# A change to a kernel

A Trainium2 kernel in raw Bass. Each change is traced through the code before it is run; then its result is given, and at the end why.

## The inputs

The reference program's inputs, by name, type and shape:

~~~text
x: float32 [16, 256, 1024]
ctx_2048: float32 [16, 256, 1024]
L0_attn_w_q: float32 [1024, 1024]
L0_attn_w_k: float32 [1024, 1024]
L0_attn_w_v: float32 [1024, 1024]
L0_attn_w_o: float32 [1024, 1024]
L0_ffn_A: float32 [8, 64, 1024]
L0_ffn_B: float32 [8, 1024, 64]
L0_ffn_Wr: float32 [8, 1024]
L0_ffn_br: float32 [8]
~~~

## The kernel

This version passes the check below. Parts that the changes do not touch are left out, as marked.

~~~python
from contextlib import ExitStack
import numpy as np
import concourse.bass as bass
from concourse import mybir
F32 = mybir.dt.float32
F16 = mybir.dt.float16
U32 = mybir.dt.uint32
I16 = mybir.dt.int16
MANTISSA, ONE_BITS = 0x007FFFFF, 0x3F800000
BF16 = mybir.dt.bfloat16
ALU = mybir.AluOpType
ACT = mybir.ActivationFunctionType
AX = mybir.AxisListType
P = 128
NB = 16
T = 256
NT = T // P
D = 1024
DT = D // P
H = 16
HD = D // H
NPAIR = H // 2
# ... lines 23 to 71 left out
def masked_scores(dve, scores, least, bank, mask, scale, done):
    for n, cols, hidden in ((0, slice(0, P), mask[:, P:2 * P]), (1, slice(P, 3 * P), mask[:])):
        dve.tensor_tensor_reduce(scores[:, cols], bank[:, cols], hidden, scale, NO_SCORE,
                                 ALU.add, ALU.min, least[:, n:n + 1]).then_inc(done, 1)
def exponentials(act, prob, least, sums=None):
    for n, cols in enumerate((slice(0, P), slice(P, 3 * P))):
        last = act.activation(prob[:, cols], prob[:, cols], ACT.Exp, scale=-1.0,
# ... lines 79 to 89 left out
def program(nc, x, ctx, w_q, w_k, w_v, w_o, A, B, Wr, br, rope_cos, rope_sin, out):
    scratch = nc.dram_tensor("after_self_attention", (NB, T, D), F32, kind="Internal").ap()
    queries = nc.dram_tensor("queries", (NB, NT, P, 2 * D), F16, kind="Internal").ap()
# ... lines 93 to 111 left out
def second_half_inputs(nc, st, name, between):
    def sb(what, shape, dt=F32):
        return st.enter_context(nc.sbuf_tensor(f"{what}_{name}", shape, dt))
    kept = [sb("aT", [P, 2, DT, ER], F16), sb("bT", [P, 2, ERT, D], F16), sb("kv", [P, NT, D]),
# ... lines 116 to 119 left out
def self_attention(nc, consts, banks, mats, rope_cos, rope_sin, x, scratch, queries,
# ... lines 121 to 129 left out
    aT, bT, kv, rT, bias, rank_of, kT, qT0, v2, a_in, b_in, r_in = begun
# ... lines 131 to 135 left out
    v = sb("v", [P, 2, NT, H, HD + 1], F16)
# ... lines 137 to 178 left out
    x_t = x.rearrange("b (n p) d -> (b n) p d", p=P)
    scr_t = scratch.rearrange("b (n p) d -> (b n) p d", p=P)
    q_t = queries.rearrange("b n p d -> (b n) p d")
# ... lines 182 to 207 left out
    def staged(n):
# ... lines 209 to 212 left out
        return (stage0, stage1)[slot(n)][:], count[:], sign[:], rows[:]
    def slot(n):
# ... lines 215 to 261 left out
    with st:
# ... lines 263 to 307 left out
        s_ready = sem("s_ready")
# ... lines 309 to 341 left out
        def weights_loaded(n):
            if n < NQKV:
                return w_in[n % NS], 16 * (n // NS + 1)
            return wo_in[slot(n)], 16 * len([k for k in range(NQKV, n + 1) if slot(k) == slot(n)])
# ... lines 346 to 365 left out
        def _(sp):
# ... lines 367 to 375 left out
            def load_first():
                sp.wait_ge(j_ready, ready(("qk", GP - 1, 0)))
                sp.dma_start(kv[:], ctx[0].rearrange("(n p) d -> p n d", p=P)).then_inc(kv_in, 16)
# ... lines 379 to 406 left out
            def load_x(m):
                sp.wait_ge(x_lo, split[before(("x", m))] + 1)
                sp.dma_start(xin[:], x_t[m]).then_inc(x_in, 16)
# ... lines 410 to 423 left out
            def store_queries(m):
                sp.wait_ge(*transposed(("q", m)))
                sp.dma_start(q_t[m], q2T[:].rearrange("p a q -> p (a q)")).then_inc(q_out, 16)
            def load_sum(m):
# ... lines 428 to 430 left out
                sp.dma_start(tile(("q", m)), x_t[m]).then_inc(sum_loaded(m)[0], 16)
# ... lines 432 to 462 left out
            for m in range(NT):
                sp.dma_start(tile(("x", m)), x_t[m]).then_inc(x_first[m], 16)
# ... lines 465 to 509 left out
        def _(pe):
# ... lines 511 to 535 left out
            def scores(g):
# ... lines 537 to 539 left out
                causal_scores(pe, ps_s, lambda i, r, n: qk[r, i, 0, bass.ts(n, P)],
                              lambda i, r: qk[r, i, 1], s_ready)
# ... lines 542 to 575 left out
            def expert_transposes(c):
# ... lines 577 to 595 left out
                else:
                    if c == NX:
                        pe.wait_ge(kv_in, 16)
                    for a in range(2):
                        for n in range(NT):
                            last = pe.transpose(to[:, bass.ts(a * NT + n, P)],
                                                kv[:, n, bass.ts(2 * (c - NX) + a, P)], ident[:])
# ... lines 603 to 623 left out
        def _(act):
# ... lines 625 to 642 left out
            def high_first_values(n):
                if n == 0:
                    act.wait_ge(kv_in, 16)
                act.activation(v2[:, 0, n, 0], kv[:, n], ACT.Copy).then_inc(first_hi, 1)
# ... lines 647 to 651 left out
            def high_values(c):
# ... lines 653 to 656 left out
                act.activation(v[:, 0, j // 2, bass.ts(j % 2, H // 2), 0:HD],
# ... lines 658 to 724 left out
        def _(pool):
# ... lines 726 to 728 left out
            def low_first_values(n):
                pool.wait_ge(first_hi, n + 1)
                pool.tensor_tensor(v2[:, 0, n, 1], kv[:, n], v2[:, 0, n, 0], ALU.subtract)
# ... lines 732 to 792 left out
        def _(dve):
# ... lines 794 to 859 left out
            def low_values(c):
                b, j = c[1], c[2]
                heads = bass.ts(j % 2, H // 2)
# ... lines 863 to 882 left out
            def maxima(g):
                for e in range(2):
                    dve.wait_ge(s_ready, 2 * g + e + 1)
# ... lines 886 to 889 left out
            def rotated(g):
# ... lines 891 to 900 left out
                if g > 0:
                    dve.wait_ge(s_ready, 2 * g)
# ... lines 903 to 954 left out
def second_half(nc, consts, banks, scratch, queries, ctx, begun, left, yT_last, out):
# ... lines 956 to 966 left out
    x_t = scratch.rearrange("b (n p) d -> b p n d", p=P)
    q_t = queries.rearrange("b n p d -> b p n d")
    ctx_t = ctx.rearrange("b (n p) d -> b p n d", p=P)
    out_t = out.rearrange("b (n p) d -> b p n d", p=P)
# ... lines 971 to 1007 left out
    with st:
        aT, bT, kv, rT, bias, rank_of, kT, qT0, v = begun[0:9]
        qT1, x1, x2_0, hg = second_half_inputs(
            nc, st, "kept", (("qT1", [P, NT, 2 * D], F16), ("x1", [P, 2, NT, D]),
                             ("x2_0", [P, NT, D]), ("hg", [P, NT, ER])))[9:]
        qT = [qT0, qT1]
# ... lines 1014 to 1024 left out
        mv = sb("mv2", [P, NT, 2])
        rstd = sb("rstd2", [P, NT])
        nothing = sb("nothing2", [P, 1])
        minus_mean = sb("minus_mean", [P, NT])
        offset = sb("offset", [P, NT])
        minus_half = sb("minus_half2", [P, NT])
        logit = sb("logit", [P, NT, E])
        top = sb("top", [P, NT])
        gap = sb("gap", [P, NT, E])
        gexp = sb("gexp", [P, NT, E])
        rank = sb("rank", [P, NT, E])
        best = sb("best", [P, NT])
        total = sb("total", [P, NT])
        weight = sb("weight", [P, NT])
        onehot = sb("onehot", [P, NT, E])
        gate = sb("gate", [P, NT, E])
        x2_1 = sb("x2_1", [P, NT, D])
        sb("unused", [P, 2 * D + 256])
        x3T = sb("x3T", [P, 2, DT, T], F16)
        x2 = [x2_0, x2_1, sb("x2_2", [P, NT, D])]
        hT = sb("hT", [P, 2, NT, ERT, P], F16)
        q_last = sb("q_last", [P, NT, D])
        qh_last = sb("qh_last", [P, NT, 2, D], F16)
        ctx_in, x1_in = sem("ctx_in"), sem("x1_in")
        kT_in = [sem(f"kT_in{k}") for k in range(2)]
        sums_out = sem("sums_out")
        out_ready = sem("out_ready")
        out_scaled = sem("out_scaled2")
        q_last_in = sem("q_last_in")
        q_stat = sem("q_stat")
        q_pow = sem("q_pow")
        q_norm = sem("q_norm")
        q_hi = sem("q_hi")
        q_lo = sem("q_lo")
        qT_in = [sem(f"qT_in{k}") for k in range(2)]
        out_done = [sem(f"out_done{k}") for k in range(3)]
        j_ready = sem("j_ready2")
        j_free = [sem(f"j_free2_{k}") for k in range(NBANK)]
        hi_done = sem("hi_done2")
        v_hi = sem("v_hi2")
        v_done = sem("v_done2")
        s_ready = sem("s_ready2")
        max_done = sem("max_done2")
        exp_done = sem("exp_done2")
        prob_hi = sem("prob_hi2")
        prob_lo = sem("prob_lo2")
        probT_in = [sem(f"probT_in2_{k}") for k in range(2)]
        o_ready = sem("o_ready2")
        recip_done = sem("recip_done2")
        y_done = sem("y_done2")
        x2_done = sem("x2_done")
        ln_stat = sem("ln_stat2")
        ln_pow = sem("ln_pow2")
        ln_done = sem("ln_done2")
        gate_done = sem("gate_done")
        gating = sem("gating")
        l_ready = sem("l_ready")
        l_read = sem("l_read")
        gap_exp = sem("gap_exp")
        zeroed = sem("zeroed2")
        block = st.enter_context(nc.Block())
        def bank(c):
            return ps_j[place[c] % NBANK]
        def ready(c):
            return len([o for o in order[:place[c] + 1] if o[0] != "o"])
        def freed(c):
            return j_free[place[c] % NBANK], place[c] // NBANK + 1
        def halves_done(c):
            return len([o for o in order[:place[c] + 1] if o[0] in "xt"])
        def transposed(g):
            return probT_in[g % 2], 16 * (g // 2 + 1)
        def keys_in(b):
            return kT_in[b % 2], 16 * NT * ((b + 1) // 2)
        @block.sync
        def _(sp):
            def transpose_probabilities(g):
                sp.wait_ge(prob_lo, g + 1)
                if g > 1:
                    sp.wait_ge(o_ready, g - 1)
                sp.dma_start_transpose(
# ... lines 1105 to 1121 stand in the diff
                                       qh_last[:, n].rearrange("p i d -> p (i d)")) \
                    .then_inc(q_last_in, 16)
            def store_sum(n):
                for j in (2 * n, 2 * n + 1):
                    sp.wait_ge(*freed(("o", NB - 1, j)))
                sp.dma_start(x_t[NB - 1][:, n], sums[n]).then_inc(sums_out, 16)
            def transpose_keys(b, n):
                sp.wait_ge(v_done, 2 * (b - 1) + n + 1)
                if b > 1:
                    sp.wait_ge(s_ready, H * (b - 1))
# ... lines 1132 to 1167 stand in the diff
                if place[c] >= NBANK:
                    pe.wait_ge(*freed(order[place[c] - NBANK]))
                return bank(c)
            def transposes(src, c):
                to = claim(c)
                for a in range(2):
                    for n in range(NT):
                        last = pe.transpose(to[:, bass.ts(a * NT + n, P)],
                                            src[:, n, bass.ts(2 * c[2] + a, P)], ident[:])
                last.then_inc(j_ready, 1)
            def scores(g):
                b, t = g // NPAIR, g % NPAIR
                slot = b % 2
# ... lines 1181 to 1187 stand in the diff
                    pe.wait_ge(max_done, 4 * g)
                causal_scores(pe, ps_s,
                              lambda i, r, n: qT[slot][r, n, bass.ts(DT * i + t, P)],
                              lambda i, r: kT[r, slot, i, t], s_ready)
            def weighted_sums(g):
                b, t = g // NPAIR, g % NPAIR
                if t == 0 and b > 0:
                    pe.wait_ge(v_done, 2 * b)
                if g > 0:
                    pe.wait_ge(y_done, g)
                pe.wait_ge(*transposed(g))
                for e in range(2):
                    last = weights_times_values(pe, ps_o[:, e],
                                                lambda i, k: probT[:, g % 2, e, i, k],
                                                v[:, b % 2].rearrange(
                                                    "p n i (h d) -> p i n h d", d=HD),
                                                2 * t + e, HD)
                last.then_inc(o_ready, 1)
            def logits(f):
                pe.wait_ge(*freed(("x", f, 3)))
                pe.wait_ge(y_done, min(NPAIR * (f + 2) - 1 - SUMS, GP))
                for n in range(NT):
                    last = split_product(pe, ps_l[:, n],
                                         lambda i, a: x3T[:, i, a, bass.ts(n, P)],
                                         lambda i, a: rT[:, i, a, :], DT)
                last.then_inc(l_ready, 1)
            def hidden(f, n, part):
                to = claim(("h", f, n)) if part is FIRST else bank(("h", f, n))
                last = split_product(pe, to[:], lambda i, a: x3T[:, i, a, bass.ts(n, P)],
                                     lambda i, a: aT[:, i, a, :], DT, part)
                if part is SECOND:
                    last.then_inc(j_ready, 1)
            def hidden_transposes(f, n):
                to = claim(("t", f, n))
                pe.wait_ge(*freed(("h", f, n)))
                for a in range(ERT):
                    last = pe.transpose(to[:, bass.ts(a, P)], hg[:, n, bass.ts(a, P)], ident[:])
                last.then_inc(j_ready, 1)
            def expert_out(f, j):
                n, half = j // 2, j % 2
                to = claim(("e", f, j))
                pe.wait_ge(*freed(("t", f, n)))
                split_product(pe, to[:], lambda i, a: hT[:, i, n, a, :],
                              lambda i, a: bT[:, i, a, bass.ts(half, BANK)], ERT) \
                    .then_inc(j_ready, 1)
            def out_projection(j, a):
                to = claim(("o", NB - 1, j)) if a == 0 else bank(("o", NB - 1, j))
                if (j, a) == (0, 0):
                    pe.wait_ge(yT_last, 16 * NT)
                last = split_product(pe, to[:], lambda i, a: yT[:, i, a, bass.ts(j // 2, P)],
                                     lambda i, a: woT[:, half_tile(i, a), bass.ts(j % 2, BANK)],
                                     DT, (a,), exact=1)
                if a == DT - 1:
                    last.then_inc(out_ready, 1)
            for g in range(GEND):
                if g < GP:
                    scores(g)
                if g % NPAIR == NPAIR - 1 and 0 <= g // NPAIR - 1 < NB:
                    logits(g // NPAIR - 1)
                if 0 <= g - SUMS < GP:
                    weighted_sums(g - SUMS)
                for j, a in out_parts.get(g, []):
                    out_projection(j, a)
                for kind, b, k, part in listed(EXTRA, g):
                    if kind == "x":
                        pe.wait_ge(ln_done, 2 * b + 2)
                        transposes(x3, ("x", b, k))
                    elif kind == "h":
                        hidden(b, k, part)
                    elif kind == "t":
                        hidden_transposes(b, k)
                    else:
                        expert_out(b, k)
        @block.scalar
        def _(act):
            def high(dst, c):
                act.wait_ge(j_ready, ready(c))
                act.activation(dst, bank(c)[:], ACT.Copy).then_inc(hi_done, 1)
            def pair(k):
                return slice(2 * k, 2 * k + 2)
            def high_of(c):
                kind, b, k = c
                if kind == "t":
# ... lines 1271 to 1277 stand in the diff
            def norm_apply(f, a):
                act.wait_ge(ln_pow, 2 * f + 2)
                if f > 0:
                    act.wait_ge(j_ready, ready(("x", f - 1, 3)))
                act.activation(x3[:, a, :], x2[f % 3][:, a, :], ACT.Identity,
                               scale=rstd[:, a:a + 1], bias=offset[:, a:a + 1]) \
                    .then_inc(ln_done, 1)
            def gate_exp(f):
                act.wait_ge(gating, 7 * f + 2)
                act.activation(gexp[:], gap[:], ACT.Exp).then_inc(gap_exp, 1)
            def probabilities(g):
                for e in range(2):
                    act.wait_ge(max_done, 4 * g + 2 * e + 2)
                    if g > SUMS:
                        act.wait_ge(recip_done, g - SUMS)
                    exponentials(act, prob[:, g % 2, e], negmax[:, g % 2, e],
                                 psums[:, g % (SUMS + 1), e]).then_inc(exp_done, 1)
                act.wait_ge(exp_done, 2 * g + 2)
                if g > 1:
                    act.wait_ge(*transposed(g - 2))
                act.activation(halves[:, g % 2, :, 0, :], prob[:, g % 2], ACT.Copy) \
                    .then_inc(prob_hi, 1)
            def high_last_queries(n):
                act.wait_ge(q_norm, n + 1)
                act.activation(qh_last[:, n, 0], q_last[:, n], ACT.Copy).then_inc(q_hi, 1)
            for g in range(GEND):
                r, s = g // NPAIR, g % NPAIR
                if s == 5 and 0 <= r - 1 < NB:
                    norm_apply(r - 1, 1)
                for c in listed(HIGH_AHEAD, g):
                    high(high_of(c), c)
                if g < GP:
                    probabilities(g)
                if r == NB - 2 and s >= NPAIR - NT:
                    high_last_queries(s - (NPAIR - NT))
                if s == 7 and 0 <= r - 1 < NB:
                    gate_exp(r - 1)
                if s == 4 and 0 <= r - 1 < NB:
                    norm_apply(r - 1, 0)
                if s in (3, 4) and r + 1 < NB:
                    values(r + 1, s - 3)
        @block.gpsimd
        def _(pool):
            def reciprocal_root(n):
                pool.wait_ge(ln_stat, 8 * n + 8)
                pool.tensor_tensor(rstd[:], rstd[:], minus_half[:], ALU.pow) \
                    .then_inc(ln_pow, 1)
                pool.wait_ge(ln_pow, 2 * n + 1)
                pool.tensor_tensor(offset[:], minus_mean[:], rstd[:], ALU.mult) \
                    .then_inc(ln_pow, 1)
            def values(b, n):
                pool.wait_ge(v_hi, 2 * b + n - 1)
                pool.tensor_tensor(v[:, b % 2, n, 1], kv[:, n], v[:, b % 2, n, 0],
                                   ALU.subtract).then_inc(v_done, 1)
# ... lines 1332 to 1338 stand in the diff
                                   x1[:, b % 2, :, pair], ALU.add).then_inc(x2_done, 1)
            def low_probabilities(g):
                pool.wait_ge(prob_hi, g + 1)
                pool.tensor_tensor(halves[:, g % 2, :, 1, :], prob[:, g % 2],
                                   halves[:, g % 2, :, 0, :], ALU.subtract).then_inc(prob_lo, 1)
            pool.memset(minus_half[:], -0.5).then_inc(zeroed, 1)
            for e in range(E):
                pool.memset(rank_of[:, e:e + 1], float(E - e)).then_inc(zeroed, 1)
            pool.wait_ge(zeroed, 1 + E)
            def last_root():
                pool.wait_ge(q_stat, 3 * NT + 1)
                pool.tensor_tensor(q_rstd[:], q_rstd[:], minus_half[:], ALU.pow) \
                    .then_inc(q_pow, 1)
            def low_last_queries(n):
                pool.wait_ge(q_hi, n + 1)
                pool.tensor_tensor(qh_last[:, n, 1], q_last[:, n], qh_last[:, n, 0],
                                   ALU.subtract).then_inc(q_lo, 1)
            for g in range(GEND):
                r, s = g // NPAIR, g % NPAIR
                if s == 4 and 0 <= r - 1 < NB:
                    reciprocal_root(r - 1)
                if r == NB - 2 and s == NPAIR - NT:
                    last_root()
                if 0 <= g - SUMS < GP:
                    residual(g - SUMS)
                if g < GP:
                    low_probabilities(g)
                if r == NB - 2 and s >= NPAIR - NT:
                    low_last_queries(s - (NPAIR - NT))
                if s in (3, 4) and r + 1 < NB:
                    values(r + 1, s - 3)
        @block.vector
        def _(dve):
            def half_stats(f, j):
                for a in range(NT):
                    dve.bn_stats(stats_x2[:, a, j, :], x2[f % 3][:, a, bass.ts(j, BANK)]) \
                        .then_inc(ln_stat, 1)
            def norm_sums(n):
                if n > 0:
                    dve.wait_ge(ln_done, 2 * n)
                dve.wait_ge(ln_stat, 8 * n + 4)
                dve.memset(nothing[:], 0.0)
                for a in range(NT):
                    dve.bn_aggr(mv[:, a, :], stats_x2[:, a]).then_inc(ln_stat, 1)
                dve.wait_ge(ln_stat, 8 * n + 6)
                dve.tensor_scalar(rstd[:], mv[:, :, 1], LN_EPS, None, ALU.add) \
                    .then_inc(ln_stat, 1)
                dve.tensor_scalar(minus_mean[:], mv[:, :, 0], -1.0, None, ALU.mult) \
                    .then_inc(ln_stat, 1)
            def low(dst, hi, c):
                dve.wait_ge(hi_done, halves_done(c))
                src = bank(c)[:].rearrange("p (a n) -> p a n", a=hi.shape[1])
                dve.tensor_tensor(dst, src, hi, ALU.subtract).then_inc(freed(c)[0], 1)
            def low_pair(to, c):
                a = slice(2 * c[2], 2 * c[2] + 2)
                low(to[:, 1, a, :], to[:, 0, a, :], c)
            def add_expert_out(f, j):
                c = ("e", f, j)
                z = x2[f % 3][:, j // 2, bass.ts(j % 2, BANK)]
                dve.wait_ge(j_ready, ready(c))
                dve.scalar_tensor_tensor(z, bank(c)[:], 1.0 / (E_SCALE * R), z,
                                         ALU.mult, ALU.add).then_inc(freed(c)[0], 1)
            def biased_logits(f):
                dve.wait_ge(l_ready, f + 1)
                if NPAIR * (f + 2) - 1 - SUMS < GP:
                    dve.wait_ge(o_ready, NPAIR * (f + 2) - SUMS)
                dve.scalar_tensor_tensor(
                    logit[:], ps_l, 1.0 / E_SCALE,
                    bias[:].unsqueeze(1).broadcast_to([P, NT, E]),
                    ALU.mult, ALU.add).then_inc(l_read, 1)
            def gate_first(f):
                dve.wait_ge(l_read, f + 1)
                dve.tensor_reduce(top[:], logit[:], AX.X, ALU.max).then_inc(gating, 1)
                dve.wait_ge(gating, 7 * f + 1)
                dve.tensor_tensor(gap[:], logit[:], top[:].unsqueeze(2).broadcast_to([P, NT, E]),
                                  ALU.subtract).then_inc(gating, 1)
                dve.wait_ge(gating, 7 * f + 2)
                if f == 0:
                    dve.wait_ge(zeroed, 1 + E)
                dve.scalar_tensor_tensor(rank[:], gap[:], 0.0,
                                         rank_of[:].unsqueeze(1).broadcast_to([P, NT, E]),
                                         ALU.is_equal, ALU.mult).then_inc(gating, 1)
                dve.wait_ge(gating, 7 * f + 3)
                dve.tensor_reduce(best[:], rank[:], AX.X, ALU.max).then_inc(gating, 1)
            def gate_second(f):
                dve.wait_ge(gap_exp, f + 1)
                dve.tensor_reduce(total[:], gexp[:], AX.X, ALU.add).then_inc(gating, 1)
                dve.wait_ge(gating, 7 * f + 5)
                dve.reciprocal(weight[:], total[:]).then_inc(gating, 1)
                dve.tensor_tensor(onehot[:], rank[:], best[:].unsqueeze(2).broadcast_to([P, NT, E]),
                                  ALU.is_equal).then_inc(gating, 1)
                dve.wait_ge(gating, 7 * f + 7)
                dve.scalar_tensor_tensor(gate[:], onehot[:], 1.0 / E_SCALE,
                                         weight[:].unsqueeze(2).broadcast_to([P, NT, E]),
                                         ALU.mult, ALU.mult).then_inc(gate_done, 1)
            def gated(f, n):
                c = ("h", f, n)
                dve.wait_ge(j_ready, ready(c))
                if n == 0:
                    dve.wait_ge(gate_done, f + 1)
                dve.tensor_tensor(hg[:, n].rearrange("p (e r) -> p e r", e=E),
                                  bank(c)[:].rearrange("p (e r) -> p e r", e=E),
                                  gate[:, n].unsqueeze(2).broadcast_to([P, E, R]),
                                  ALU.mult).then_inc(freed(c)[0], 1)
            def maxima(g):
                for e in range(2):
                    dve.wait_ge(s_ready, 2 * g + e + 1)
                    if g > 1:
                        dve.wait_ge(prob_lo, g - 1)
                    masked_scores(dve, prob[:, g % 2, e], negmax[:, g % 2, e], ps_s[e], mask,
                                  -1.0, max_done)
            def normalised(g):
                b, t = g // NPAIR, g % NPAIR
# ... lines 1452 to 1458 stand in the diff
                    ps_o[:, :, :, 0:HD],
# ... lines 1460 to 1466 stand in the diff
                                     x1[:, (NB - 1) % 2, n, bass.ts(j, BANK)]).then_inc(q_stat, 1)
                dve.wait_ge(q_stat, 2 * NT)
                dve.memset(nothing[:], 0.0)
                for n in range(NT):
                    dve.bn_aggr(q_mv[:, n, :], q_stats[:, n]).then_inc(q_stat, 1)
                dve.wait_ge(q_stat, 3 * NT)
                dve.tensor_scalar(q_rstd[:], q_mv[:, :, 1], LN_EPS, float(HD), ALU.add,
                                  ALU.mult).then_inc(q_stat, 1)
            def last_queries(n):
                dve.wait_ge(q_pow, 1)
                dve.tensor_scalar(q_last[:, n], x1[:, (NB - 1) % 2, n], q_mv[:, n, 0:1],
                                  q_rstd[:, n:n + 1], ALU.subtract, ALU.mult).then_inc(q_norm, 1)
            def add_projection(j):
                c = ("o", NB - 1, j)
                z = sums[j // 2][:, bass.ts(j % 2, BANK)]
                dve.wait_ge(out_ready, j + 1)
                dve.tensor_tensor(bank(c)[:], bank(c)[:], factor_o[:, bass.ts(j % 2, BANK)],
                                  ALU.mult).then_inc(out_scaled, 1)
                dve.wait_ge(out_scaled, j + 1)
                dve.tensor_tensor(z, bank(c)[:], z, ALU.add).then_inc(freed(c)[0], 1)
            for g in range(GEND):
                r, s = g // NPAIR, g % NPAIR
                if g < GP:
                    maxima(g)
                if r == NB - 2 and s >= NPAIR - NT:
                    last_queries(s - (NPAIR - NT))
                if s == 7 and 0 <= r - 1 < NB:
                    biased_logits(r - 1)
                if 0 <= g - SUMS < GP:
                    normalised(g - SUMS)
                if g in out_added:
                    add_projection(out_added[g])
                for kind, b, k in listed(LAST, g):
                    if kind == "x":
                        low_pair(x3T, ("x", b, k))
                    elif kind == "t":
                        low(hT[:, 1, k], hT[:, 0, k], ("t", b, k))
                    elif kind == "gate":
                        gate_first(b)
                    elif kind == "e":
                        add_expert_out(b, k)
                    else:
                        if k == 0:
                            gate_second(b)
                        gated(b, k)
                if r == NB - 2 and s == NPAIR - NT - 1:
                    last_stats()
                if s == 7 and r < NB:
                    dve.wait_ge(x2_done, NPAIR * r + NPAIR // 2)
                    half_stats(r, 0)
                if s == 3 and 0 <= r - 1 < NB:
                    dve.wait_ge(x2_done, NPAIR * r)
                    half_stats(r - 1, 1)
                    norm_sums(r - 1)
def rope_tables():
    half = HD // 2
    freq = (np.float32(1) / np.float32(10000) ** (np.arange(half, dtype=np.float32)
                                                  / np.float32(half))).astype(np.float32)
    angle = np.outer(freq, np.arange(T, dtype=np.float32)).astype(np.float64)
    cos = np.tile(np.cos(angle), (4, 1))
    sin = np.concatenate([-np.sin(angle), np.sin(angle)] * 2)
    return cos.astype(np.float32), sin.astype(np.float32)
INPUTS = ("x", "ctx_2048", "L0_attn_w_q", "L0_attn_w_k", "L0_attn_w_v", "L0_attn_w_o",
          "L0_ffn_A", "L0_ffn_B", "L0_ffn_Wr", "L0_ffn_br")
def kernel(**inputs):
    import concourse.bacc as bacc
    from concourse.bass_utils import run_bass_kernel_spmd
    nc = bacc.Bacc("TRN2", target_bir_lowering=False, num_devices=1)
    cos, sin = rope_tables()
    arrays = {"in_" + name: np.ascontiguousarray(inputs[name]) for name in INPUTS}
    arrays["rope_cos"], arrays["rope_sin"] = cos, sin
    aps = [nc.dram_tensor(name, a.shape, F32, kind="ExternalInput").ap()
           for name, a in arrays.items()]
    out = nc.dram_tensor("out", (NB, T, D), F32, kind="ExternalOutput").ap()
    program(nc, *aps, out)
    result = run_bass_kernel_spmd(nc, [arrays], core_ids=[0])
    return result.results[0]["out"]
~~~

## The check

Each version is built for the chip and then run in the instruction-level simulator with its race detector on. The run must end, and the outputs must be finite and agree with the reference within bounds. A version can fail by a data race, a semaphore race, a deadlock, NaN or inf, wrong values, a read of memory that it has not written, or a refusal by the build. The simulator fills memory that was never written with NaN and refuses most reads of bytes that still belong to an earlier tile.

## Change 1, to the kernel above

~~~diff
--- before.py
+++ after.py
@@ -1105,17 +1105,31 @@
                     probT[:, g % 2].rearrange("p e i k q -> p (e i k) q"),
                     halves[:, g % 2].rearrange("p e i n -> p (e i n)")) \
                     .then_inc(transposed(g)[0], 16)
-            def store(f):
+            def store(f, n):
                 if f < NB - 1:
-                    for j in range(4):
+                    for j in (2 * n, 2 * n + 1):
                         sp.wait_ge(*freed(("e", f, j)))
-                    sp.dma_start(out_t[f], x2[f % 3][:]).then_inc(out_done[f % 3], 16)
+                    sp.dma_start(out_t[f][:, n], x2[f % 3][:, n]).then_inc(out_done[f % 3], 16)
                 else:
-                    for j in range(4):
+                    for j in (2 * n, 2 * n + 1):
                         cols = bass.ts(j % 2, BANK)
                         sp.wait_ge(*freed(("e", f, j)))
-                        sp.dma_start(out_t[f][:, j // 2, cols], x2[f % 3][:, j // 2, cols]) \
+                        sp.dma_start(out_t[f][:, n, cols], x2[f % 3][:, n, cols]) \
                             .then_inc(out_done[f % 3], 16)
+            def load_context(b, n):
+                if b > 1:
+                    sp.wait_ge(v_done, 2 * (b - 1))
+                sp.dma_start(kv[:, n], ctx_t[b][:, n]).then_inc(ctx_in, 16)
+            def load_queries(b, n):
+                if b > 1:
+                    sp.wait_ge(s_ready, H * (b - 1))
+                sp.dma_start(qT[b % 2][:, n], q_t[b][:, n]).then_inc(qT_in[b % 2], 16)
+            def load_sums(b, n):
+                if b > 1:
+                    sp.wait_ge(x2_done, NPAIR * (b - 1))
+                if b == NB - 1:
+                    sp.wait_ge(sums_out, 16 * NT)
+                sp.dma_start(x1[:, b % 2, n], x_t[b][:, n]).then_inc(x1_in, 16)
             def transpose_last_queries(n):
                 sp.wait_ge(q_lo, n + 1)
                 sp.dma_start_transpose(qT[(NB - 1) % 2][:, n].rearrange("p (a q) -> p a q", q=P),
@@ -1132,36 +1146,35 @@
                 sp.dma_start_transpose(
                     kT[:, b % 2, :, :, bass.ts(n, P)].rearrange("p i a q -> p (i a) q"),
                     v[:, b % 2, n].rearrange("p i d -> p (i d)")).then_inc(keys_in(b)[0], 16)
-            sp.dma_start(kv[:], ctx_t[1]).then_inc(ctx_in, 16)
-            sp.dma_start(x1[:, 0], x_t[0]).then_inc(x1_in, 16)
+            for n in range(NT):
+                load_context(1, n)
+            for n in range(NT):
+                load_sums(0, n)
             for g in range(GP):
                 b, s = g // NPAIR, g % NPAIR
-                if s in (5, 6) and b + 1 < NB:
-                    transpose_keys(b + 1, s - 5)
-                if s == 6 and b + 2 < NB:
-                    sp.wait_ge(v_done, 2 * (b + 1))
-                    sp.dma_start(kv[:], ctx_t[b + 2]).then_inc(ctx_in, 16)
-                if s == 0 and b >= 3:
-                    store(b - 3)
                 if g - 1 in out_added and out_added[g - 1] % 2:
                     store_sum(out_added[g - 1] // 2)
-                if s == 2 and b + 2 < NB:
-                    if b > 0:
-                        sp.wait_ge(s_ready, H * b)
-                    sp.dma_start(qT[(b + 1) % 2][:], q_t[b + 1]).then_inc(qT_in[(b + 1) % 2], 16)
-                if s == 4 and b + 1 < NB:
-                    if b > 0:
-                        sp.wait_ge(x2_done, NPAIR * b)
-                    if b == NB - 2:
-                        sp.wait_ge(sums_out, 16 * NT)
-                    sp.dma_start(x1[:, (b + 1) % 2], x_t[b + 1]).then_inc(x1_in, 16)
                 if b == NB - 2 and s >= NPAIR - NT:
                     transpose_last_queries(s - (NPAIR - NT))
                 transpose_probabilities(g)
+                if s in (0, 1) and b >= 3:
+                    store(b - 3, s)
+                if s == 1 and 1 <= b < NB - 1:
+                    load_context(b + 1, 1)
+                if s in (2, 3) and b + 2 < NB:
+                    load_queries(b + 1, s - 2)
+                if s in (4, 5) and b + 1 < NB:
+                    transpose_keys(b + 1, s - 4)
+                if s in ((3, 4) if b == NB - 2 else (6, 7)) and b + 1 < NB:
+                    load_sums(b + 1, s - (3 if b == NB - 2 else 6))
+                if s == 7 and b + 2 < NB:
+                    load_context(b + 2, 0)
             for f in range(NB - 3, NB):
-                store(f)
+                for n in range(NT):
+                    store(f, n)
             for k in range(3):
-                sp.wait_ge(out_done[k], 16 * (len(range(k, NB, 3)) + (3 if k == (NB - 1) % 3 else 0)))
+                sp.wait_ge(out_done[k],
+                           16 * NT * (len(range(k, NB, 3)) + (1 if k == (NB - 1) % 3 else 0)))
         @block.tensor
         def _(pe):
             def claim(c):
@@ -1181,7 +1194,7 @@
                 if t == 0 and b > 0:
                     pe.wait_ge(*keys_in(b))
                     if b < NB - 1:
-                        pe.wait_ge(qT_in[slot], 16 * ((b + 1) // 2))
+                        pe.wait_ge(qT_in[slot], 16 * NT * ((b + 1) // 2))
                     else:
                         pe.wait_ge(q_last_in, 16 * NT)
                 if g > 0:
@@ -1271,7 +1284,7 @@
                     return hT[:, 0, k]
                 return x3T[:, 0, pair(k), :]
             def values(b, n):
-                act.wait_ge(ctx_in, 16 * b)
+                act.wait_ge(ctx_in, 16 * NT * b)
                 if b > 1:
                     act.wait_ge(o_ready, NPAIR * (b - 1))
                 act.activation(v[:, b % 2, n, 0], kv[:, n], ACT.Copy).then_inc(v_hi, 1)
@@ -1332,7 +1345,7 @@
             def residual(g):
                 b, t = g // NPAIR, g % NPAIR
                 if t == 0:
-                    pool.wait_ge(x1_in, 16 * (b + 1))
+                    pool.wait_ge(x1_in, 16 * NT * (b + 1))
                 pool.wait_ge(y_done, g + 1)
                 pair = bass.ts(t, P)
                 pool.tensor_tensor(x2[b % 3][:, :, pair], x2[b % 3][:, :, pair],
@@ -1452,7 +1465,7 @@
                 dve.wait_ge(o_ready, g + 1)
                 dve.reciprocal(rinv[:], psums[:, g % (SUMS + 1)]).then_inc(recip_done, 1)
                 if t == 0 and b > 2:
-                    dve.wait_ge(out_done[b % 3], 16 * (b // 3))
+                    dve.wait_ge(out_done[b % 3], 16 * NT * (b // 3))
                 dve.wait_ge(recip_done, g + 1)
                 dve.tensor_tensor(
                     x2[b % 3][:, :, bass.ts(t, P)].rearrange("p n (e d) -> p e n d", e=2),
@@ -1460,7 +1473,7 @@
                     rinv[:].unsqueeze(3).broadcast_to([P, 2, NT, HD]),
                     ALU.mult).then_inc(y_done, 1)
             def last_stats():
-                dve.wait_ge(x1_in, 16 * NB)
+                dve.wait_ge(x1_in, 16 * NT * NB)
                 for n in range(NT):
                     for j in range(2):
                         dve.bn_stats(q_stats[:, n, j, :],
~~~

### Trace

1. The diff, hunk by hunk.
 - Hunk 1 splits `store(f)` into `store(f, n)` (x2 → out, `out_done`) and adds `load_context` (kv, `ctx_in`), `load_queries` (qT, `qT_in`) and `load_sums` (x1, `x1_in`).
 - Hunk 2 re-times the SP loop: loads, stores and key transposes now follow `transpose_probabilities(g)`. The final loop and final `out_done` waits change.
 - Hunk 3: the PE wait on `qT_in` becomes `16 * NT * ((b + 1) // 2)`.
 - Hunk 4: the ACT wait becomes `ctx_in`, `16 * NT * b`.
 - Hunk 5: the Pool wait becomes `x1_in`, `16 * NT * (b + 1)`.
 - Hunks 6 and 7: the DVE waits become `out_done`, `16 * NT * (b // 3)`, and `x1_in`, `16 * NT * NB`.

2. Shapes. With NT = 2, `kv[:, n]` and `ctx_t[b][:, n]` are [128, 1024]; `qT[..][:, n]` and `q_t[b][:, n]` are [128, 2048] F16; `x1[:, b % 2, n]` and `x_t[b][:, n]` are [128, 1024] F32. No cast occurs, both sides agree, and SP is the HWDGE queue for a plain copy. The two halves together cover what the single DMA covered.

3. Context trips. Before the loop, `load_context(1, 0)` and `(1, 1)` bring `ctx_in` to 32, which `values(1, n)` awaits. At b=0, s=7 comes `load_context(2, 0)`; at b=1, s=1 comes `load_context(2, 1)`; total 64 for `values(2, n)` at r=1, s=3,4. Last: (15, 0) at b=13, s=7 and (15, 1) at b=14, s=1, total 480 = 32·15.
 Can a load overwrite kv while it is read? Each load in the loop has `sp.wait_ge(v_done, 2 * (b - 1))`, so Pool has finished both subtractions of the previous block, and those follow ACT's copies through `v_hi`. The same wait proves that the previous total was reached, so loads of two blocks never share the semaphore unresolved. The Trainium skill warns that two DMAs in flight on one semaphore make intermediate values meaningless; here only the full sum of both halves is awaited. Closed.

4. Queries. s=2,3 of b=0..13 load blocks 1..14. Slot 1 for b=1 needs 32·1; slot 0 for b=2 needs 32·1, since block 0 uses `qT0` already filled; b=14 needs 32·7, from loads 2,4,...,14. The reuse wait `s_ready >= H * (b - 1)` says that every score through block b-2 is done, which is the slot's last reader and had awaited the previous load. Block 15 still uses `q_last_in`. Closed.

5. Key transposes move to s=4,5. For n=0 the wait is `v_done >= 2b + 1`. Pool issues `values(b+1, 0)` at the end of step 3, before `low_probabilities` of step 4, whose `prob_lo` SP has already awaited. The n=1 case is the same at step 5. kT reuse is guarded by `s_ready >= H * (b - 1)` in the function's own b. No later step is needed, so this closes.

6. Stores. At b≥3, s=0 and 1 store halves 0 and 1 of f=b-3; `add_expert_out` writes `x2[f % 3][:, j // 2]`, so j = 2n, 2n+1 is exactly half n. Counts: k=0 holds f=0,3,...,12 with two stores each and f=15 with four, 14 stores = 224; the wait is 32·(6+1) = 224. k=1 and k=2 have 10 stores, 160 = 32·5. DVE at b=15 awaits 32·5 = 160, from f=0..12. Right.

7. Could the later second store deadlock? DVE's `normalised(8b)` at step 8b+SUMS needs `store(b - 3, 1)`, which follows `transpose_probabilities(8b + 1)`. That needs `prob_lo` of 8b+1, which Pool issues after `residual(8b + 1 - SUMS)`.
 With SUMS=1, that residual would itself need `normalised(8b)`: a cycle. With SUMS=2 it needs `normalised(8b - 1)`, already passed; `maxima(8b + 1)` is also earlier on DVE, and ACT needs only `recip_done` of earlier pairs.
 The definition of SUMS is left out. The lines bound it above: DVE at s=3 awaits `x2_done >= NPAIR * r`, so SUMS≤4. Below, nothing printed settles it; the `SUMS + 1` ring fits a lag of two or three. The cycle stays a residual risk, not a finding.

8. Sums. `x1_in`: the initial loads give 32 for block 0; at b=0..13, s=6,7 load b+1. Reuse waits `x2_done >= NPAIR * (b - 1)` cover the previous tenant's last reader.
 Does a load of b+1 mix with an unproved load of b? SP has passed `prob_lo` of step 8b+6, which Pool increments after `residual(8b + 6 - SUMS)`; with SUMS≤4 that is at or past 8b, whose `x1_in` wait was passed. For b=14 the first load comes after the step-115 transpose; the old load at s=4 also stood directly after that transpose, so its ordering against load 14 is what it was there: complete if SUMS≤3.

9. Last block. `last_stats` on DVE at g=117 awaits 32·16 = 512; the second half is issued on SP at g=116, behind `transpose_keys(15, 0)`. That needs Pool's `values(15, 0)`, queued before `low_probabilities(116)`, which SP awaits anyway. ACT and Pool at step 116 need DVE only through steps up to 116 (among them `norm_sums` at s=3, `maxima(116)` and `normalised(116 - SUMS)`). No cycle.
 `sums_out >= 32` is now awaited at g=115 instead of 116. `store_sum(1)` is issued at the step after its `out_added` entry; an entry at exactly 115 would put the store behind the wait and hang. The schedule of `out_added` is left out. Any entry up to 114 is safe.

10. Last query transposes stay at s=6,7, ahead of that step's probability transpose; their inputs come from `last_stats` at s=5, fed at s=4. All transposes remain on SP, one stream. The remaining tail stores wait on their own `freed` counts. Closed.

11. Weighing. Every printed count is consistent, every reuse has its guard, and the loads land before their consumers' steps. The riskiest new access is the half-wise reload of kv, closed by `sp.wait_ge(v_done, 2 * (b - 1))`. What remains is a possible hang if SUMS is 1 or if `out_added` reaches step 115; no printed line shows either. The forecast is a pass.

Verdict before the run: it passes the check (chance of passing: 83 in 100).

### Result

The version passed the check. It also gave the right result on a Trainium2 chip.

## Why change 1 passed

A near version deadlocked:

~~~text
DeadlockException: Deadlock detected!
simulate(): machine quiescent with 51 timeline(s) still parked — deadlock:
  core 0 I-25171: parked on SemWait { wait: SyncWait { sync_type: semaphore, id: 207, ant_name: Some("v_done2"), wait_mode: sem_ge_imm, wait_value: Some(4), wait_reg: None }, receive_overhead_ns: 0 }
  core 0 I-26282: parked on SemWait { wait: SyncWait { sync_type: semaphore, id: 213, ant_name: Some("probT_in2_0"), wait_mode: sem_ge_imm, wait_value: Some(80), wait_reg: None }, receive_overhead_ns: 29 }
~~~

From that version to this one:

~~~diff
--- before.py
+++ after.py
@@ -1119,5 +1119,5 @@
             def load_context(b, n):
                 if b > 1:
-                    sp.wait_ge(v_done, 2 * b)
+                    sp.wait_ge(v_done, 2 * (b - 1))
                 sp.dma_start(kv[:, n], ctx_t[b][:, n]).then_inc(ctx_in, 16)
             def load_queries(b, n):
~~~

The easiest place to break is the guard on reloading `kv` in `load_context`. `values(b, n)` on Pool adds one to `v_done` per half from block 1 on, so blocks up to b-1 leave `v_done` at 2 * (b - 1). `sp.wait_ge(v_done, 2 * (b - 1))` therefore waits for the last reader of the old contents and for nothing later. For b = 2 it asks for 2, which `values(1, 0)` and `values(1, 1)` give at g = 3 and 4, before the load at g = 7.

The near version asked for `2 * b`, which is 4 for `load_context(2, 0)`. Those counts come from `values(2, n)`, which need `v_hi` from ACT, and ACT's copies await `ctx_in` at 16 * 2 * 2 = 64, fed by this very load. I-25171, parked on `v_done2` at 4, is this SP wait. With SP held at the end of g = 7, `transpose_probabilities(8)` is never issued. Its target is 16 * (8 // 2 + 1) = 80, which is what I-26282 awaits on `probT_in2_0`; that is likely `weighted_sums(8)` on PE or `probabilities(10)` on ACT, as the message names no engine.

The deciding rule comes from the code: a reload must be ordered after the previous contents' readers, but may not wait for a count that depends on the load itself or on anything queued behind it. The message confirms it.

The trace in hindsight. The forecast was right. Step 3 decided it: it placed both context halves, counted `ctx_in` to 64 and 480, and tied `v_done` at `2 * (b - 1)` to the previous block's subtractions.



Steps 7 and 9 rested on left-out lines, and step 8 on a condition on SUMS. The pass settles step 7's doubt: SUMS of 1 or less would close the cycle through `store(b - 3, 1)`, so SUMS is at least 2. It also settles that the entry of `out_added` for the second store is not at 115 or later. For step 8 no race was found in the simulated run; whether SUMS is 3 or less is still not printed.

To carry over. When a load is split and moved on an in-order issuing queue, recount each reuse wait: it must cover the last reader of the old contents, yet count no increment that depends on the load itself or on anything queued behind it.
